# A change to a kernel

A Trainium2 kernel in raw Bass. Each change is traced through the code before it is run; then its result is given, and at the end why.

## The inputs

From the reference program:

~~~python
kernel_name = 'mk_adaln_d1_jaxref_r4_8db7de'
~~~

The reference program's inputs, by name, type and shape:

~~~text
L0_attn_in_features: float32 [8, 512, 256]
L0_attn_q_proj_weight: float32 [256, 256]
L0_attn_k_proj_weight: float32 [256, 256]
L0_attn_v_proj_weight: float32 [256, 256]
L0_attn_o_proj_weight: float32 [256, 256]
L0_ffn_ln_g: float32 [256]
L0_ffn_ln_b: float32 [256]
L0_ffn_wq: float32 [256, 256]
L0_ffn_wk: float32 [256, 256]
L0_ffn_wv: float32 [256, 256]
L0_ffn_wo: float32 [256, 256]
L0_ffn_gate_w: float32 [8, 256]
L0_ffn_w1: float32 [8, 256, 1024]
L0_ffn_b1: float32 [8, 1024]
L0_ffn_w2: float32 [8, 1024, 256]
L0_ffn_b2: float32 [8, 256]
L0_c: float32 [8, 256]
L0_wmod: float32 [256, 1536]
~~~

## The kernel

This version passes the check below. Parts that the changes do not touch are left out, as marked.

~~~python
from contextlib import ExitStack
import numpy as np
import concourse.bass as bass
from concourse import mybir
F32 = mybir.dt.float32
BF16 = mybir.dt.bfloat16
I32 = mybir.dt.int32
ALU = mybir.AluOpType
ACT = mybir.ActivationFunctionType
AX_X = mybir.AxisListType.X
P = 128
LN_EPS = 1e-5
GATE_MIN = 0.25
NEWTON = 3
GUESS_STEPS = 3
# ... lines 16 to 21 stand in the diff
M_PARTS = 3
SLICES = 8
# ... lines 24 to 26 left out
BLANK_SLICES = ((3, 7), (6, 7))
TILES = 2
TILE_ROWS = 64
PASSES = (2, 1)
MAX_ROW = 61
ONES_DMAS = 18
UNIT_HEADS = 8
GROUP = 4
BATCHES = 8
LOOPS = BATCHES - 2
UNITS = ((0, 1), (2, 3, 4, 5))
T_STEPS = 4
VALUES_SLOT = (3, 1)
ROWS_AFTER = 2
NORMALISE_AFTER = 3
TURN_SLOT = 1
NEWTON_PIECE = 3 + GUESS_STEPS
# ... lines 44 to 47 left out
    first = head_at(k) * TILES // GROUP * TILE_ROWS
    return slice(first, first + TILE_ROWS)
def column_of(a, g, i, k):
    per = GROUP // TILES
    return (g % (UNIT_HEADS // GROUP) * PASSES[a] + i) * per + head_at(k) % per
PIECES = {"ffn_sum": 2, "expert_in": 2, "expert_out": 4}
# ... lines 54 to 82 stand in the diff
                    else:
# ... lines 84 to 112 stand in the diff
def place_at(plan, ats, items):
    for at, item in zip(ats, items, strict=True):
        plan.setdefault(at, []).extend(in_pieces(*item) if item[0] in PIECES else [item])
def steps_of_attention(off, a):
    return [(off, a, s) for s in range(T_STEPS * HEADS[a] // GROUP)]
def layernorm_items(off, n):
    return [("layernorm", off, n, piece) for piece in range(LN_PIECES)]
def place_norm(plan, ats, off, n):
    place_at(plan, ats, layernorm_items(off, n))
def features_items(off, n):
    return [("to_features", off, n, c) for c in range(2)]
def v_items(a, off):
    return [("v", off, a, t) for t in range(T_STEPS)]
def qk_items(a, off):
    return [("qk", off, a, t, oc, half) for t in range(2) for oc in range(2) for half in range(2)]
def out_items(off):
    return [("attention_out", off, t) for t in range(T_STEPS)]
def place_experts(plan, off, at):
# ... lines 131 to 133 left out
    for j, start in ((0, at + 4 * SLOTS), (1, at + 8 * SLOTS)):
# ... lines 135 to 142 left out
        if j == 0:
            items.append(("load_expert_in", off, 1))
        place_at(plan, (start + 2, start + 2 * SLOTS), [("expert_out", off, j, k) for k in range(2)])
# ... lines 146 to 178 stand in the diff
    place(beside, 7, [("bias_part", 0, 0), ("bias_columns", 0)])
    place_at(beside, (11, 13), [("head_features", 1, 0, 0), ("head_features", 1, 0, 1)])
# ... lines 181 to 198 left out
    place(beside, n1 + 36, [("stacks", 1, 3)])
    place_experts(beside, 0, n1 + 15)
# ... lines 201 to 208 stand in the diff
    place_at(beside, (11, 13), [("head_features", 1, 0, 0), ("head_features", 1, 0, 1)])
    place_at(beside, (15, 17, 19, 23), out_items(1))
# ... lines 211 to 218 left out
    for u, at in zip(UNITS[1], (88, 103, 135, 167), strict=True):
# ... lines 220 to 222 left out
    place(beside, n1 + 48, [("load_gate", 1), ("load_expert_in", 1, 0), ("load_expert_out", 1, 0)])
# ... lines 224 to 232 stand in the diff
        return ["scores%d" % ((GROUP * item[3] + item[4]) % 3)]
# ... lines 234 to 242 left out
BANKS = ("scores0", "scores1", "scores2", "max0", "max1", "max2", "out", "side")
# ... lines 244 to 247 left out
        count = dict.fromkeys(BANKS, 0)
        unfinished = set()
        assert len(set(items)) == len(items)
        for item in items:
# ... lines 252 to 266 left out
        for bank in BANKS:
            begun[bank] += turns * count[bank]
    return fills, per_loop
def build(nc, x, wq1, wk1, wv1, wo1, ln_g, ln_b, wq2, wk2, wv2, wo2, w1, b1, w2, b2, c, wmod, out):
    _, S, D = x.shape
    E, _, F = w1.shape
    T = S // P
    C = D // P
    FT = F // P
# ... lines 276 to 279 left out
    q_dram = [nc.dram_tensor("q_parts0", (2, SLICES, D, S), BF16, kind="Internal").ap(),
              nc.dram_tensor("q_parts1", (2, C, SLICES, P, S), BF16, kind="Internal").ap()]
    k_dram = [nc.dram_tensor("k_parts0", (2, SLICES, D, S), BF16, kind="Internal").ap(),
              nc.dram_tensor("k_parts1", (2, C, SLICES, P, S), BF16, kind="Internal").ap()]
    mod_dram = nc.dram_tensor("mod_rows", (BATCHES, 4 * D), F32, kind="Internal").ap()
    with ExitStack() as ctx:
# ... lines 286 to 289 left out
        def sem(name):
            return ctx.enter_context(nc.semaphore(name))
        region = {b: psum("bank_" + b, [P, 512])[:, :] for b in BANKS}
        outb, side = region["out"], region["side"]
        ident = sb("ident", [P, P])
        causal = sb("causal", [P, S])
        zeros = sb("zeros", [P, P], BF16)
        q_stack = [sb("q_stack%d" % n, [P, UNIT_HEADS, S], BF16) for n in range(3)]
        k_stack = [sb("k_stack%d" % n, [P, UNIT_HEADS, S], BF16) for n in range(3)]
        probs = [sb("probs%d" % n, [P, GROUP, S]) for n in range(2)]
        v_tile = [sb("v_tile%d" % a, [P, T, HEADS[a], WIDTH[a] + 1]) for a in range(2)]
        w_qkv = [[sb("w%s%d" % (n, a), [P, C, D]) for n in "qkv"] for a in range(2)]
        w_o = [sb("wo%d" % a, [P, C, D]) for a in range(2)]
# ... lines 303 to 307 left out
        x1 = sb("x1", [P, T, D])
        x_res = sb("x_res", [P, T, D])
        normed = [sb("normed%d" % n, [P, T, D]) for n in range(2)]
        ffn_x = normed[1]
        ffn_xT_next = sb("ffn_xT_next", [P, C, S])
        ffn_xT = sb("ffn_xT", [P, C, S])
        act_T = sb("act_T", [P, C, S])
        parts = [sb("parts%s" % n, [P, 3, C, S], BF16) for n in "qk"]
# ... lines 316 to 327 left out
        mod_bc = sb("mod_bc", [P, 3, D])
        gb_bc = sb("gb_bc", [P, D])
        b2_bc = sb("b2_bc", [P, 2, D])
        mod_T = sb("mod_T", [P, 2 * C, BATCHES])
        mod_cur = sb("mod_cur", [P, 2 * C])
        b1_T = sb("b1_T", [P, E * FT])
        b1_cur = sb("b1_cur", [P, 2, FT])
        lng_T = sb("lng_T", [P, C])
        lnb_T = sb("lnb_T", [P, C])
        stats = sb("stats", [P, 3, T, 6])
        mean_var = sb("mean_var", [P, 3, T, 2])
        rstd = sb("rstd", [P, 3, T])
        root = sb("root", [P, 3, 2, T])
        c_T = sb("c_T", [P, C, BATCHES])
        silu = sb("silu", [P, 3, C, BATCHES])
# ... lines 343 to 345 left out
        mod_row = hidden_T[0:BATCHES, 0:4, :]
# ... lines 347 to 351 left out
        stage_w = [stage(w_in, C * D * i, (C, D)) for i in range(4)]
        stage_w2 = [stage(w_out, C * D * i, (C, D)) for i in range(2)]
        stage_b1 = stage(w_out, 2 * C * D, (1, P))[:, 0, :]
        stage_mod = probs[0][:, :, :].rearrange("p a s -> p (a s)")[:, 0:C * 768].rearrange("p (c n) -> p c n", c=C)
        stage_mod2 = probs[1][:, :, :].rearrange("p a s -> p (a s)")[:, 0:C * 768].rearrange("p (c n) -> p c n", c=C)
        filled = {b: sem("filled_" + b) for b in BANKS}
# ... lines 358 to 371 stand in the diff
        ones_in = sem("ones_in")
# ... lines 373 to 377 left out
        x_kept = sem("x_kept")
# ... lines 379 to 382 left out
        normed_made = [sem("normed_made%d" % n) for n in range(3)]
# ... lines 384 to 386 left out
        parts_stored = [sem("parts_stored%d" % a) for a in range(2)]
        stack_loaded = [sem("stack_loaded%d" % u) for u in range(6)]
# ... lines 389 to 394 left out
        ffn_scaled = sem("ffn_scaled")
        ffn_x_made = sem("ffn_x_made")
# ... lines 397 to 399 left out
        w_out_loaded = sem("w_out_loaded")
# ... lines 401 to 406 stand in the diff
            if value > 0:
# ... lines 408 to 416 stand in the diff
                             if i[0] not in PIECES or i[-1] == PIECES[i[0]] - 1]
                for turn in range(LOOPS if name == "loop" else 1):
                    for item in items:
                        if item[0] in share:
                            fs = [(bank, turn * per_loop[bank] + n) for bank, n in filled_by(name, item)]
                            share[item[0]](item[1] + turn + (LOOPS if name == "after" else 0), fs, *item[2:])
# ... lines 423 to 426 left out
        def buffer_of(u, b):
            if (b == 0 and u < 2 or b == BATCHES - 1 and u >= 2):
                return (u + 1) % 3
            return u % 3
# ... lines 431 to 444 left out
        def unit_of(a, h):
            return UNITS[a][h // UNIT_HEADS]
# ... lines 447 to 452 stand in the diff
            for j in range(2):
                sp.sem_inc(y_stored[j], 1)
            sp.sem_inc(y_made, 1)
            def load_x(b, f):
                wait(sp, normed_made[0], T * b)
                sp.dma_start(x_in[:, :, :], x[b].rearrange("(t p) d -> p t d", p=P)).then_inc(x_loaded, 16)
            def load_residual(b, f):
                wait(sp, x1_made, T * b)
# ... lines 461 to 466 stand in the diff
                wait(sp, y_made, 2 * b + 1)
                sp.dma_start(gb_bc[:, :], mod_dram[b, 3 * D:4 * D].partition_broadcast(P)).then_inc(gate_loaded, 16)
                for j in range(2):
                    sp.dma_start(b2_bc[:, j, :], b2[(b * 2 + j) % E].partition_broadcast(P)).then_inc(gate_loaded, 16)
            hidden_fill = {}
            def expert_in(b, f, j, n):
# ... lines 473 to 478 stand in the diff
                    bank, _ = hidden_fill[0]
                    wait(sp, filled[bank], number(hidden_fill[0]) + 1)
# ... lines 481 to 486 stand in the diff
                if half == 0:
                    return
                wait(sp, split_made[a], 8 * b + 2 * (2 * t + oc) + 2)
                dram = (q_dram, k_dram)[t][a][b % 2]
                dst = dram[:, oc * P:(oc + 1) * P, :] if a == 0 else dram[oc]
                dst = dst.rearrange("i p s -> p i s")
                for at, (part, n, again) in zip(FIRST_SLICES[a], (Q_COPIES, K_COPIES)[t], strict=True):
                    src = parts[t][:, part:part + 1, oc, :].broadcast_to([P, n, S]) if again else parts[t][:, part:part + n, oc, :]
# ... lines 495 to 517 stand in the diff
                per, at = GROUP // TILES, column_of(a, g, PASSES[a] - 1, 0)
                wait(sp, max_split[a], 4 * groups * b + 4 * g + 4)
                for m in range(M_PARTS):
                    dst = q_stack[buffer_of(u, b)][MAX_ROW + m:P:TILE_ROWS, at:at + per, :]
                    sp.dma_start(dst.rearrange("p h (q t) -> p (h q) t", t=P), max_parts[:, g % 2, m, :]).then_inc(max_stored[a][g % 2], 16)
            def expert_out(b, f, j, k):
                if k == 0:
                    return
# ... lines 526 to 544 stand in the diff
                for i in range(2):
# ... lines 546 to 548 left out
                for oc in range(C):
                    dst = q_dram[1][n, oc, BLANK_SLICES[1][0]:SLICES].rearrange("i p s -> p i s")
                    sp.dma_start(dst, blank[:, 0:2, :]).then_inc(ones_in, 16)
            for n in range(3):
                for t in range(TILES):
# ... lines 554 to 568 stand in the diff
        def _(pool):
            pool.memset(ident[:, :], 0.0).then_inc(const_made, 1)
# ... lines 571 to 614 left out
            def scores(b, f, a, s, k):
# ... lines 616 to 621 left out
                pool.affine_select(out=tile, in_=tile, compare_op=ALU.is_ge, fill=0.0, base=0,
# ... lines 623 to 629 stand in the diff
                    pool.tensor_tensor(ffn_x[:, t, :], ffn_x[:, t, :], mod_bc[:, 2, :], ALU.add).then_inc(ffn_x_made, 1)
            def attention_out(b, f, t):
# ... lines 632 to 656 left out
            def newton_step(b, n, part):
# ... lines 658 to 665 left out
                elif part % 4 == 2:
                    ins = pool.tensor_scalar(t, t, 1.5, None, ALU.add)
# ... lines 668 to 680 stand in the diff
                if t == 0 and oc == 0 and half == 0:
                    other, count = previous(a, b)
                    wait(act, parts_stored[other], 16 * copies * count)
# ... lines 684 to 692 left out
            def to_features(b, f, n, cc):
                if n == 0:
                    return
# ... lines 696 to 703 stand in the diff
                q0 = (s % T) * P if CAUSAL[a] else 0
# ... lines 705 to 745 left out
            def bias_columns(b, f):
                for j in range(2):
                    e = (b * 2 + j) % E
                    nc.scalar.activation(b1_cur[:, j, :], b1_T[:, e * FT:(e + 1) * FT], ACT.Copy).then_inc(b1_made, 1)
            def keep_v(b, f):
                wait(act, values_done[1], steps_of[1] * b)
# ... lines 752 to 802 stand in the diff
            def to_features(b, f, n, cc):
# ... lines 804 to 967 left out
            def expert_out(b, f, j, k, part):
# ... lines 969 to 974 left out
                for ft in range(2 * part, 2 * part + 2):
                    ins = pe.matmul(region[bank][:, 0:D], hidden_T[:, ft, k * P:(k + 1) * P],
# ... lines 977 to 990 stand in the diff
                    wait(dve, rstd_made[n], ROOT_STEPS * b + part)
# ... lines 992 to 995 left out
# ... lines 996 to 1001 stand in the diff
# ... lines 1002 to 1017 left out
                elif piece > NEWTON_PIECE:
                    half = piece - NEWTON_PIECE - 1
# ... lines 1020 to 1025 stand in the diff
            def to_features(b, f, n, cc):
# ... lines 1027 to 1094 left out
            def expert_out(b, f, j, k):
                (bank, _), = f
                wait(dve, filled[bank], number(f[0]) + 1)
# ... lines 1098 to 1136 stand in the diff
            dve.wait_ge(gate_step, 7)
# ... lines 1138 to 1154 stand in the diff
_OUTS = [((8, 512, 256), "float32")]
def kernel(**inputs):
# ... lines 1157 to 1160 left out
    for name in _INS:
        a = np.ascontiguousarray(inputs[name])
        arrays[f"in_{name}_dram"] = a
        args.append(nc.dram_tensor(f"in_{name}_dram", a.shape, mybir.dt.from_np(a.dtype), kind="ExternalInput").ap())
    for i, (shape, dtype) in enumerate(_OUTS):
        dt = mybir.dt.from_np(np.dtype(dtype))
        args.append(nc.dram_tensor(f"out_{i}_dram", shape, dt, kind="ExternalOutput").ap())
# ... lines 1168 to 1170 left out
~~~

## The check

Each version is built for the chip and then run in the instruction-level simulator with its race detector on. The run must end, and the outputs must be finite and agree with the reference within bounds. A version can fail by a data race, a semaphore race, a deadlock, NaN or inf, wrong values, a read of memory that it has not written, or a refusal by the build. The simulator fills memory that was never written with NaN and refuses most reads of bytes that still belong to an earlier tile.

## Change 1, to the kernel above

~~~diff
--- before.py
+++ after.py
@@ -16,6 +16,7 @@
 ROOT_STEPS = GUESS_STEPS + 1 + 4 * NEWTON
 MASKED = -1e30
 LEAD = 8
+FIRST_LEAD = 7
 HEADS = (16, 32)
 WIDTH = (16, 8)
 CAUSAL = (True, False)
@@ -54,29 +55,37 @@
 SLOTS = GROUP
 def in_pieces(*item):
     return [(*item, part) for part in range(PIECES[item[0]])]
-def attention(main, lead, beside, handed=(), hand_on=None):
+def one_each(steps):
+    return [(step,) for step in steps]
+def attention(main, lead, beside, handed=(), hand_on=None, rows_after=(ROWS_AFTER, ROWS_AFTER), sooner={}):
     out, waiting = [], {}
     for at, item in handed:
         waiting.setdefault(at, []).append(item)
+    def later(at, item):
+        at = sooner.get(item, at)
+        if at is not None:
+            waiting.setdefault(at, []).append(item)
     count = max(len(main), len(lead))
     early = set()
     for p in range(count):
-        for half in (range(2), range(2, SLOTS)):
-            for k in half:
-                if p < len(main):
+        steps = lead[p] if p < len(lead) else ()
+        for h, half in enumerate((range(2), range(2, SLOTS))):
+            if p < len(main):
+                for k in half:
                     out.append(("scores", *main[p], k))
-            for k in half:
-                if p < len(lead) and k not in early:
-                    out.append(("maxima", *lead[p], k))
-                early.discard(k)
+            if len(steps) == 2:
+                out += [("maxima", *steps[h], k) for k in range(GROUP)]
+            elif steps:
+                out += [("maxima", *steps[0], k) for k in half if k not in early]
+            early.difference_update(half)
             ready = [item for k in half for item in waiting.pop((p, k), [])]
             out += sorted(ready, key=lambda item: item[0] != "values")
             for k in half:
                 for item in beside.pop(p * SLOTS + k, []):
                     if item[0] == "maxima_early":
-                        if p + 1 < len(lead):
+                        if p + 1 < len(lead) and lead[p + 1]:
                             early.add(item[1])
-                            out.append(("maxima", *lead[p + 1], item[1]))
+                            out.append(("maxima", *lead[p + 1][0], item[1]))
                     elif item[0] == "values_early":
                         early.add("values")
                         out.append(("values", *main[p]))
@@ -84,29 +93,28 @@
                         out.append(item)
         if p < len(main):
             off, a, s = main[p]
-            at = (p + 1, VALUES_SLOT[a])
             if "values" in early:
                 early.discard("values")
             else:
-                waiting.setdefault(at, []).append(("values", *main[p]))
+                later((p + 1, VALUES_SLOT[a]), ("values", *main[p]))
             if s % T_STEPS == T_STEPS - 1:
                 half = p * 2 + 2 + VALUES_SLOT[a] // 2 + 1
-                waiting.setdefault((half // 2, half % 2 * 2 + 1), []).append(("sums_out", *main[p]))
-        if p < len(main):
-            off, a, s = main[p]
-            if s % T_STEPS == T_STEPS - 1:
-                waiting.setdefault((p + NORMALISE_AFTER, TURN_SLOT), []).append(("normalise", off, a, s // T_STEPS))
-        if p < len(lead) and lead[p][2] % GROUP == GROUP - 1:
-            waiting.setdefault((p + ROWS_AFTER, TURN_SLOT), []).append(("max_rows", lead[p][0], lead[p][1], lead[p][2] // GROUP))
+                later((half // 2, half % 2 * 2 + 1), ("sums_out", *main[p]))
+                later((p + NORMALISE_AFTER, TURN_SLOT), ("normalise", off, a, s // T_STEPS))
+        for off, a, s in steps:
+            if s % GROUP == GROUP - 1:
+                later((p + rows_after[a], TURN_SLOT), ("max_rows", off, a, s // GROUP))
     for p, k in sorted(waiting):
         if hand_on is None:
             out += waiting[p, k]
         else:
-            hand_on += [((p - count, k), (i[0], i[1] - 1, *i[2:])) for i in waiting[p, k]]
+            hand_on += [((p - count, k), i) for i in waiting[p, k]]
     for slot in sorted(beside):
         assert slot >= count * SLOTS
         out += [item for item in beside[slot] if not item[0].endswith("_early")]
     return out
+def turn_on(handed):
+    return sorted((at, (i[0], i[1] - 1, *i[2:])) for at, i in handed)
 def place(plan, at, items, every=1):
     for n, item in enumerate(items):
         plan.setdefault(at + n * every, []).append(item)
@@ -146,33 +154,51 @@
         if j == 0:
             plan[start + 2 * SLOTS].append(("load_expert_out", off, 1))
 def sections():
-    start = [("load_x", 0), *layernorm_items(0, 0)]
-    before = [("load_mod", 0), *features_items(0, 0), ("load_x", 1)]
-    before += v_items(0, 0) + qk_items(0, 0)
-    before += [("stacks", 0, 0), ("stacks", 0, 1), *layernorm_items(1, 0), *features_items(1, 0),
-               ("load_residual", 0), ("load_gate", 0)]
-    ahead = steps_of_attention(0, 0) + steps_of_attention(1, 0)
-    before += attention([], ahead[:LEAD], {})
+    norm = layernorm_items(0, 0)
+    start = [("load_x", 0), *norm[:NEWTON_PIECE + 1]]
+    norm_1, qk_0 = layernorm_items(1, 0), qk_items(0, 0)
+    first = [*norm[NEWTON_PIECE + 1:], ("load_x", 1), *features_items(0, 0)]
+    for n, item in enumerate(qk_0):
+        first.append(item)
+        if n == 7:
+            first.append(("stacks", 0, 0))
+        first += norm_1[n - 3:n - 2] if 3 <= n < 7 else norm_1[4:NEWTON_PIECE + 1] if n == 7 else []
+    second = v_items(0, 0)
+    before = [("stacks", 0, 1)]
     beside = {}
-    place_at(beside, range(1, 17, 2), qk_items(0, 1))
+    place(beside, 1, norm_1[NEWTON_PIECE + 1:])
+    place_at(beside, (5, 7), features_items(1, 0))
+    place(beside, 8, [("load_residual", 0), ("load_mod", 0)])
+    place_at(beside, (17, 21, 25), qk_items(0, 1)[:3])
+    ahead = one_each(steps_of_attention(0, 0) + steps_of_attention(1, 0))
+    early = []
+    before += attention([], ahead[:FIRST_LEAD], beside, hand_on=early, sooner={("max_rows", 0, 0, 0): (4, 1)})
+    beside = {}
+    place_at(beside, (1, 5, 9, 13, 17), qk_items(0, 1)[3:])
     place(beside, 18, [("stacks", 1, 0)])
-    place(beside, 36, [("stacks", 1, 1)])
+    place(beside, 38, [("stacks", 1, 1)])
     place_at(beside, (67, 67, 69, 69), v_items(0, 1))
-    place(beside, 76, [("head_features", 0, 0, 0), ("head_features", 0, 0, 1)])
-    place_at(beside, (78, 78, 80, 80), out_items(0))
-    place(beside, 82, [("load_residual", 1)])
-    place_norm(beside, (82, 82, 83, 83, 83, 83, 83, 84, 85), 0, 1)
-    place(beside, 86, [("ffn_input", 0, 0), ("ffn_input", 0, 1), ("load_mod", 1)])
-    place(beside, 93, features_items(0, 1))
-    place_norm(beside, (89, 89, 90, 90, 90, 90, 90, 91, 92), 0, 2)
-    place(beside, 96, features_items(0, 2))
-    place_at(beside, (98, 98, 100, 100), v_items(1, 0))
-    place_at(beside, (103, 103, 106, 106, 109, 109, 111, 111), qk_items(1, 0))
-    place(beside, 114, [("stacks", 0, 2), ("stacks", 0, 3), ("keep_v", 0), ("keep_x", 0)])
-    first = []
-    before += attention(steps_of_attention(0, 0) + steps_of_attention(1, 0), ahead[LEAD:], beside, hand_on=first)
-    before += attention([], steps_of_attention(0, 1)[:LEAD], {}, hand_on=first)
-    first = sorted((at, (i[0], i[1] + 1, *i[2:])) for at, i in first)
+    place_at(beside, (72, 72), [("head_features", 0, 0, 0), ("head_features", 0, 0, 1)])
+    place_at(beside, (75, 75, 77, 77), out_items(0))
+    place(beside, 82, [("load_residual", 1), ("load_gate", 0)])
+    place_norm(beside, (77, 79, 79, 80, 80, 80, 80, 85, 86), 0, 1)
+    place_norm(beside, (87, 88, 88, 89, 89, 89, 89, 93, 94), 0, 2)
+    place(beside, 91, [("load_mod", 1)])
+    place_at(beside, (95, 97), features_items(0, 2))
+    place_at(beside, (99, 101, 103, 105, 107, 109, 111, 113), qk_items(1, 0))
+    place(beside, 113, [("stacks", 0, 2)])
+    place_at(beside, (115, 117, 118, 119), v_items(1, 0))
+    place_at(beside, (121, 123), features_items(0, 1))
+    place(beside, 124, [("keep_v", 0), ("keep_x", 0)])
+    place(beside, 126, [("stacks", 0, 3)])
+    first_2 = steps_of_attention(0, 1)[:LEAD]
+    ahead = ahead[FIRST_LEAD:]
+    ahead += [()] * (30 - len(ahead)) + [tuple(first_2[0:2]), tuple(first_2[2:4])]
+    handed = []
+    before += attention(steps_of_attention(0, 0) + steps_of_attention(1, 0), ahead, beside, early, handed,
+                        rows_after=(1, ROWS_AFTER), sooner={("normalise", 0, 0, 3): (17, 3), ("max_rows", 0, 1, 0): None})
+    before += attention([], [tuple(first_2[4:6]), tuple(first_2[6:8])], {1: [("max_rows", 0, 1, 0)]}, hand_on=handed)
+    handed.sort()
     n1 = SLOTS * T_STEPS * HEADS[1] // GROUP
     beside = {}
     place(beside, 0, [("load_x", 2), ("load_expert_in", 0, 0), ("load_expert_out", 0, 0), ("stacks", 0, 4)])
@@ -201,8 +227,8 @@
     place(beside, n1 + 64, [("load_gate", 1)])
     ahead = steps_of_attention(0, 1)[LEAD:] + steps_of_attention(2, 0) + steps_of_attention(1, 1)[:LEAD]
     left = []
-    loop = attention(steps_of_attention(0, 1) + steps_of_attention(2, 0), ahead, beside, first, left)
-    assert first == sorted(left)
+    loop = attention(steps_of_attention(0, 1) + steps_of_attention(2, 0), one_each(ahead), beside, handed, left)
+    assert handed == turn_on(left)
     beside = {}
     place(beside, 0, [("stacks", 0, 4), ("load_expert_in", 0, 0), ("load_expert_out", 0, 0)])
     place(beside, 7, [("bias_part", 0, 0), ("bias_columns", 0)])
@@ -224,9 +250,9 @@
     place(beside, n1 + 56, [("bias_part", 1, 0), ("bias_columns", 1)])
     place_experts(beside, 1, 2 * n1 + 3)
     ahead = steps_of_attention(0, 1)[LEAD:] + steps_of_attention(1, 1)
-    after = attention(steps_of_attention(0, 1) + steps_of_attention(1, 1), ahead, beside, first)
+    after = attention(steps_of_attention(0, 1) + steps_of_attention(1, 1), one_each(ahead), beside, handed)
     after = [item for item in after if item != ("keep_x", 2)]
-    return (("start", start), ("before", before), ("loop", loop), ("after", after))
+    return (("start", start), ("first", first), ("second", second), ("before", before), ("loop", loop), ("after", after))
 def banks_of(item):
     kind = item[0]
     if kind == "scores":
@@ -358,14 +384,19 @@
         drained = {b: sem("drained_" + b) for b in BANKS}
         const_made = sem("const_made")
         small_in = sem("small_in")
+        first_in = sem("first_in")
         weights_in = sem("weights_in")
+        ffn_weights_in = sem("ffn_weights_in")
         mod_in = sem("mod_in")
+        gates_in = sem("gates_in")
+        affine_in = sem("affine_in")
         silu_step = sem("silu_step")
         silu_exp = sem("silu_exp")
         pro_filled = sem("pro_filled")
         pro_drained = sem("pro_drained")
         gate_step = sem("gate_step")
         mod_rows_made = sem("mod_rows_made")
+        mod_cols_made = sem("mod_cols_made")
         mod_stored = sem("mod_stored")
         perm_done = sem("perm_done")
         ones_made = sem("ones_made")
@@ -401,6 +432,7 @@
         b1_made = sem("b1_made")
         y_made = sem("y_made")
         y_stored = [sem("y_stored%d" % j) for j in range(2)]
+        main_names = ("before", "loop", "after")
         def number(fill):
             return fill[1]
         def wait(eng, semaphore, value):
@@ -408,9 +440,9 @@
                 eng.wait_ge(semaphore, value)
         def filled_by(name, item):
             return fills[name, item] if (name, item) in fills else fills[name, (*item, 0)]
-        def walk(eng, share, in_pieces=False, start=False):
+        def walk(eng, share, names, in_pieces=False):
             for name, items in plan:
-                if (name == "start") != start:
+                if name not in names:
                     continue
                 if not in_pieces:
                     items = [i[:-1] if i[0] in PIECES else i for i in items
@@ -447,6 +479,20 @@
         stack_dmas = [4 + 4, 4 + 4, 2 + 2, 2 + 2, 2 + 2, 2 + 2]
         copies = 4 * len(Q_COPIES)
         steps_of = [T * h // GROUP for h in HEADS]
+        def load_stack(eng, b, u, dram, stack, rows):
+            a = 0 if u in UNITS[0] else 1
+            at = u % 2 * UNIT_HEADS
+            per = GROUP // TILES
+            columns = UNIT_HEADS // TILES * PASSES[a]
+            src = dram[0][b % 2] if a == 0 else dram[1][b % 2, (u - 2) // 2]
+            src = src.rearrange("i (d h) s -> (i d) h s", d=WIDTH[a])[:, at:at + UNIT_HEADS, :]
+            src = src.rearrange("(i r) (g t k) s -> t i r g (k s)", r=TILE_ROWS, t=TILES, k=per)
+            for t in range(TILES):
+                dst = stack[buffer_of(u, b)][t * TILE_ROWS:(t + 1) * TILE_ROWS, 0:columns, :]
+                dst = dst.rearrange("r (g i k) s -> r g i (k s)", i=PASSES[a], k=per)
+                for i in range(PASSES[a]):
+                    eng.dma_start(dst[0:rows, :, i, :], src[t][i][0:rows]).then_inc(stack_loaded[u], 16)
+        products = TILE_ROWS - P // SLICES
         block = ctx.enter_context(nc.Block())
         @block.sync
         def _(sp):
@@ -461,6 +507,8 @@
                 sp.dma_start(x_again[:, :, :], x[b].rearrange("(t p) d -> p t d", p=P)).then_inc(residual_loaded, 16)
             def load_mod(b, f):
                 wait(sp, ffn_x_made, T * b)
+                if b == 0:
+                    sp.wait_ge(mod_stored, 16)
                 sp.dma_start(mod_bc[:, :, :].rearrange("p v d -> p (v d)"),
                              mod_dram[b, 0:3 * D].partition_broadcast(P)).then_inc(mod_loaded, 16)
             def load_gate(b, f):
@@ -473,6 +521,9 @@
                 hidden_fill[0] = f[0]
             def load_expert_in(b, f, j):
                 e = (b * 2 + j) % E
+                if b == 0 and j == 0:
+                    sp.wait_ge(pro_drained, 9)
+                    sp.wait_ge(perm_done, 4)
                 if j == 0:
                     wait(sp, y_made, 2 * b + 1)
                 else:
@@ -481,6 +532,9 @@
                 sp.dma_start(w_in[:, :, :], w1[e].rearrange("(c p) n -> p c n", p=P)).then_inc(w_in_loaded, 16)
             def load_expert_out(b, f, j):
                 e = (b * 2 + j) % E
+                if b == 0 and j == 0:
+                    sp.wait_ge(pro_drained, 9)
+                    sp.wait_ge(perm_done, 4)
                 wait(sp, y_made, 2 * b + j + 1)
                 sp.dma_start(w_out[:, :, :], w2[e].rearrange("(f p) n -> p f n", p=P)).then_inc(w_out_loaded, 16)
             def qk(b, f, a, t, oc, half):
@@ -495,23 +549,13 @@
                     sp.dma_start(dst[:, at:at + n, :], src).then_inc(parts_stored[a], 16)
             def stacks(b, f, u):
                 a = 0 if u in UNITS[0] else 1
-                d = WIDTH[a]
-                buf = buffer_of(u, b)
                 wait(sp, parts_stored[a], 16 * copies * (b + 1))
                 wait(sp, *buffer_free(u, b))
-                at = u % 2 * UNIT_HEADS
-                per = GROUP // TILES
-                columns = UNIT_HEADS // TILES * PASSES[a]
-                products = TILE_ROWS - P // SLICES
-                for dram, stack, rows in ((q_dram, q_stack, TILE_ROWS), (k_dram, k_stack, products)):
-                    src = dram[0][b % 2] if a == 0 else dram[1][b % 2, (u - 2) // 2]
-                    src = src.rearrange("i (d h) s -> (i d) h s", d=d)[:, at:at + UNIT_HEADS, :]
-                    src = src.rearrange("(i r) (g t k) s -> t i r g (k s)", r=TILE_ROWS, t=TILES, k=per)
-                    for t in range(TILES):
-                        dst = stack[buf][t * TILE_ROWS:(t + 1) * TILE_ROWS, 0:columns, :]
-                        dst = dst.rearrange("r (g i k) s -> r g i (k s)", i=PASSES[a], k=per)
-                        for i in range(PASSES[a]):
-                            sp.dma_start(dst[0:rows, :, i, :], src[t][i][0:rows]).then_inc(stack_loaded[u], 16)
+                if b == 0 and u == 0:
+                    sp.wait_ge(ones_in, 16 * ONES_DMAS)
+                load_stack(sp, b, u, q_dram, q_stack, TILE_ROWS)
+                if b or u:
+                    load_stack(sp, b, u, k_dram, k_stack, products)
             def max_rows(b, f, a, g):
                 groups = HEADS[a] // GROUP
                 u = unit_of(a, g * GROUP)
@@ -526,19 +570,9 @@
                 wait(sp, y_made, 2 * b + j + 2)
                 half = out[b].rearrange("(j t p) d -> j p t d", j=2, p=P)[j]
                 sp.dma_start(half, y_out[:, j, :, :]).then_inc(y_stored[j], 16)
-            walk(sp, {"load_x": load_x}, start=True)
-            with nc.allow_non_contiguous_dma("a few kilobytes"):
-                for cc in range(C):
-                    sp.dma_start(c_T[:, cc, :], c[:, cc * P:(cc + 1) * P].rearrange("b p -> p b")).then_inc(small_in, 16)
-                sp.dma_start(lng_T[:, :], ln_g.rearrange("(c p) -> p c", p=P)).then_inc(small_in, 16)
-                sp.dma_start(lnb_T[:, :], ln_b.rearrange("(c p) -> p c", p=P)).then_inc(small_in, 16)
-            sp.dma_start(stage_mod, wmod[:, 0:768].rearrange("(c p) n -> p c n", p=P)).then_inc(mod_in, 16)
-            sp.dma_start(stage_mod2, wmod[:, 768:1536].rearrange("(c p) n -> p c n", p=P)).then_inc(mod_in, 16)
-            sp.dma_start(stage_b1[0:E * FT, :], b1.rearrange("e (f p) -> (e f) p", p=P)).then_inc(weights_in, 16)
+            walk(sp, {"load_x": load_x}, ("start",))
             for i, w in enumerate((wq1, wk1, wv1, wo1)):
-                sp.dma_start(stage_w[i], w.rearrange("(c p) n -> p c n", p=P)).then_inc(weights_in, 16)
-            for w, st in ((wq2, stage_w2[0]), (wk2, stage_w2[1]), (wv2, w_qkv[1][2][:, :, :]), (wo2, w_o[1][:, :, :])):
-                sp.dma_start(st, w.rearrange("(c p) n -> p c n", p=P)).then_inc(weights_in, 16)
+                sp.dma_start(stage_w[i], w.rearrange("(c p) n -> p c n", p=P)).then_inc(first_in if i < 2 else weights_in, 16)
             sp.wait_ge(ones_made, 2)
             for n in range(2):
                 src = blank[:, 0:2, :]
@@ -554,15 +588,12 @@
                     rows = slice((t + 1) * TILE_ROWS - P // SLICES, (t + 1) * TILE_ROWS)
                     sp.dma_start(k_stack[n][rows, :, :], ones.unsqueeze(1).broadcast_to([P // SLICES, UNIT_HEADS, S]))\
                       .then_inc(ones_in, 16)
-            sp.wait_ge(mod_rows_made, 6)
+            walk(sp, {"load_x": load_x, "qk": qk, "stacks": stacks}, ("first",))
+            sp.wait_ge(mod_rows_made, 4)
             sp.dma_start(mod_dram[:, :], mod_row[:, :, :].rearrange("b v d -> b (v d)")).then_inc(mod_stored, 16)
-            sp.wait_ge(mod_stored, 16)
-            sp.wait_ge(pro_drained, 9)
-            sp.wait_ge(perm_done, 4)
-            sp.wait_ge(ones_in, 16 * ONES_DMAS)
             walk(sp, {"load_x": load_x, "load_residual": load_residual, "load_mod": load_mod, "load_gate": load_gate,
                       "load_expert_in": load_expert_in, "load_expert_out": load_expert_out, "qk": qk,
-                      "stacks": stacks, "max_rows": max_rows, "expert_in": expert_in, "expert_out": expert_out})
+                      "stacks": stacks, "max_rows": max_rows, "expert_in": expert_in, "expert_out": expert_out}, main_names)
             for j in range(2):
                 sp.wait_ge(y_stored[j], 16 * BATCHES + 1)
         @block.gpsimd
@@ -623,7 +654,7 @@
                                    pattern=[[0, GROUP], [1, P]], channel_multiplier=-1).then_inc(masked_made, 1)
             def ffn_input(b, f, half):
                 for t in range(2 * half, 2 * half + 2):
-                    wait(pool, normed_made[1], T * b + t + 1)
+                    wait(pool, normed_made[1], T * (b - 1) + t + 1)
                     pool.tensor_tensor(ffn_x[:, t, :], normed[1][:, t, :], mod_bc[:, 1, :], ALU.mult).then_inc(ffn_scaled, 1)
                 for t in range(2 * half, 2 * half + 2):
                     wait(pool, ffn_scaled, T * b + t + 1)
@@ -668,13 +699,32 @@
                 else:
                     ins = pool.tensor_tensor(y, t, y, ALU.mult)
                 ins.then_inc(rstd_made[n], 1)
-            walk(pool, {"layernorm": layernorm}, start=True)
+            walk(pool, {"layernorm": layernorm, "qk": qk}, ("start", "first"))
             walk(pool, {"layernorm": layernorm, "qk": qk, "max_rows": max_rows, "scores": scores, "ffn_input": ffn_input, "bias_part": bias_part,
-                        "attention_out": attention_out, "expert_out": expert_out})
+                        "attention_out": attention_out, "expert_out": expert_out}, main_names)
         @block.scalar
         def _(act):
-            act.wait_ge(small_in, 64)
+            with nc.allow_non_contiguous_dma("a few kilobytes"):
+                for cc in range(C):
+                    act.dma_start(c_T[:, cc, :], c[:, cc * P:(cc + 1) * P].rearrange("b p -> p b")).then_inc(small_in, 16)
+            mod_cols = wmod.rearrange("(c p) n -> p c n", p=P)
+            act.dma_start(stage_mod[:, :, 0:512], mod_cols[:, :, 0:512]).then_inc(mod_in, 16)
+            act.wait_ge(small_in, 16 * C)
             nc.scalar.activation(silu[:, 0, :, :], c_T[:, :, :], ACT.Exp, scale=-1.0).then_inc(silu_exp, 1)
+            act.dma_start(stage_mod[:, :, 512:768], mod_cols[:, :, 512:768]).then_inc(gates_in, 16)
+            act.dma_start(stage_mod2, mod_cols[:, :, 768:1536]).then_inc(gates_in, 16)
+            act.dma_start(stage_b1[0:E * FT, :], b1.rearrange("e (f p) -> (e f) p", p=P)).then_inc(ffn_weights_in, 16)
+            for w, st in ((wq2, stage_w2[0]), (wk2, stage_w2[1]), (wv2, w_qkv[1][2][:, :, :]), (wo2, w_o[1][:, :, :])):
+                act.dma_start(st, w.rearrange("(c p) n -> p c n", p=P)).then_inc(ffn_weights_in, 16)
+            def stacks(b, f, u):
+                if b or u:
+                    return
+                wait(act, parts_stored[0], 16 * copies)
+                act.wait_ge(ones_in, 16 * ONES_DMAS)
+                load_stack(act, b, u, k_dram, k_stack, products)
+                with nc.allow_non_contiguous_dma("a few kilobytes"):
+                    act.dma_start(lng_T[:, :], ln_g.rearrange("(c p) -> p c", p=P)).then_inc(affine_in, 16)
+                    act.dma_start(lnb_T[:, :], ln_b.rearrange("(c p) -> p c", p=P)).then_inc(affine_in, 16)
             def qk(b, f, a, t, oc, half):
                 (bank, n), = f
                 wait(act, filled[bank], number(f[0]) + 1)
@@ -696,8 +746,11 @@
                 (bank, _), = f
                 wait(act, filled[bank], number(f[0]) + 1)
                 if n == 1:
+                    next_fill[0] = f[0]
                     nc.scalar.activation(ffn_xT_next[:, cc, :], region[bank], ACT.Copy).then_inc(drained[bank], 1)
                 else:
+                    if b == 0 and cc == 0:
+                        act.wait_ge(affine_in, 32)
                     nc.scalar.activation(act_T[:, cc, :], region[bank], ACT.Identity, bias=lnb_T[:, cc:cc + 1],
                                          scale=lng_T[:, cc:cc + 1]).then_inc(drained[bank], 1)
             def scores(b, f, a, s, k):
@@ -752,51 +805,40 @@
                 nc.scalar.activation(v_tile[1][:, :, :, 0:WIDTH[1]], v_next[:, :, :, :], ACT.Copy).then_inc(v_kept, 1)
             def ffn_sum(b, f, mc):
                 sum_fill[0] = f[0]
-            sum_fill = {}
+            sum_fill, next_fill = {}, {}
             def keep_x(b, f):
                 if sum_fill:
                     bank, _ = sum_fill[0]
                     wait(act, drained[bank], number(sum_fill[0]) + 1)
+                if next_fill:
+                    bank, _ = next_fill[0]
+                    wait(act, drained[bank], number(next_fill[0]) + 1)
                 nc.scalar.activation(ffn_xT[:, :, :], ffn_xT_next[:, :, :], ACT.Copy).then_inc(x_kept, 1)
+            walk(act, {"qk": qk, "stacks": stacks, "v": v}, ("first", "second"))
             walk(act, {"bias_columns": bias_columns, "keep_v": keep_v, "keep_x": keep_x, "ffn_sum": ffn_sum,
                        "qk": qk, "v": v, "to_features": to_features, "scores": scores, "sums_out": sums_out,
-                       "head_features": head_features, "expert_in": expert_in, "gelu_table": gelu_table, "gelu": gelu})
+                       "head_features": head_features, "expert_in": expert_in, "gelu_table": gelu_table, "gelu": gelu}, main_names)
         @block.tensor
         def _(pe):
             pe.wait_ge(const_made, 7)
             for k in range(4):
                 pe.matmul(outb[:, k * P:(k + 1) * P], zeros[:, :], zeros[:, :], start=True, stop=True)
-            maxb = (region["max0"], region["max1"])
-            pe.wait_ge(weights_in, 16 * 9)
-            n = 0
-            for i in range(4):
+            def turn_weight(i, bank):
                 for ic in range(C):
-                    if n >= 2:
-                        pe.wait_ge(pro_drained, n - 1)
                     for oc in range(C):
-                        ins = pe.transpose(maxb[n % 2][:, oc * P:(oc + 1) * P], stage_w[i][:, oc, ic * P:(ic + 1) * P],
+                        ins = pe.transpose(bank[:, ic * D + oc * P:ic * D + (oc + 1) * P], stage_w[i][:, oc, ic * P:(ic + 1) * P],
                                            ident[:, :])
-                    ins.then_inc(pro_filled, 1)
-                    n += 1
-            pe.wait_ge(pro_drained, n - 1)
-            pe.transpose(maxb[0][:, 0:E * FT], stage_b1[0:E * FT, :], ident[0:E * FT, 0:E * FT]).then_inc(pro_filled, 1)
-            pe.wait_ge(mod_in, 32)
+                ins.then_inc(pro_filled, 1)
+            pe.wait_ge(first_in, 32)
+            turn_weight(0, region["max0"])
+            turn_weight(1, region["max1"])
+            pe.wait_ge(mod_in, 16)
             pe.wait_ge(silu_step, 3)
-            stages = (stage_mod, stage_mod2)
-            for bank, lo, hi in ((region["scores0"], 512, 768), (region["scores1"], 768, 1280), (region["max2"], 1280, 1536)):
-                st, o = (stages[0], 0) if hi <= 768 else (stages[1], 768)
-                for cc in range(C):
-                    ins = pe.matmul(bank[0:BATCHES, 0:hi - lo], silu[:, 0, cc, :], st[:, cc, lo - o:hi - o],
-                                    start=(cc == 0), stop=(cc == C - 1))
-                ins.then_inc(pro_filled, 1)
             for k in range(2 * C):
                 for cc in range(C):
-                    ins = pe.matmul(region["side"][:, k * BATCHES:(k + 1) * BATCHES], stages[0][:, cc, k * P:(k + 1) * P],
+                    ins = pe.matmul(region["scores1"][:, k * BATCHES:(k + 1) * BATCHES], stage_mod[:, cc, k * P:(k + 1) * P],
                                     silu[:, 0, cc, :], start=(cc == 0), stop=(cc == C - 1))
             ins.then_inc(pro_filled, 1)
-            pe.wait_ge(pro_drained, 9)
-            pe.wait_ge(mod_rows_made, 6)
-            pe.wait_ge(perm_done, 4)
             def start_fill(f):
                 bank, _ = f
                 wait(pe, drained[bank], number(f))
@@ -977,14 +1019,32 @@
                                     w_out[:, ft, :], start=(ft == 0), stop=(ft == FT - 1))
                 if part == 3:
                     ins.then_inc(filled[bank], 1)
+            walk(pe, {"to_features": to_features_noted, "qk": qk}, ("first",), in_pieces=True)
+            pe.wait_ge(weights_in, 32)
+            turn_weight(2, region["max2"])
+            turn_weight(3, region["scores0"])
+            pe.wait_ge(ffn_weights_in, 16 * 5)
+            pe.transpose(region["scores2"][:, 0:E * FT], stage_b1[0:E * FT, :], ident[0:E * FT, 0:E * FT]).then_inc(pro_filled, 1)
+            pe.wait_ge(pro_drained, 6)
+            walk(pe, {"v": v}, ("second",), in_pieces=True)
+            pe.wait_ge(gates_in, 32)
+            pe.wait_ge(mod_cols_made, 2)
+            for bank, lo, hi in ((region["max0"], 512, 768), (region["max1"], 768, 1280), (region["scores1"], 1280, 1536)):
+                st, o = (stage_mod, 0) if hi <= 768 else (stage_mod2, 768)
+                for cc in range(C):
+                    ins = pe.matmul(bank[0:BATCHES, 0:hi - lo], silu[:, 0, cc, :], st[:, cc, lo - o:hi - o],
+                                    start=(cc == 0), stop=(cc == C - 1))
+                ins.then_inc(pro_filled, 1)
+            pe.wait_ge(pro_drained, 9)
+            pe.wait_ge(mod_rows_made, 4)
+            pe.wait_ge(perm_done, 4)
             walk(pe, {"to_features": to_features_noted, "qk": qk, "v": v, "maxima": maxima,
                       "max_rows": max_rows, "scores": scores, "values": values, "normalise": normalise_noted,
                       "head_features": head_features, "attention_out": attention_out, "ffn_sum": ffn_sum,
-                      "expert_in": expert_in, "expert_out": expert_out}, in_pieces=True)
+                      "expert_in": expert_in, "expert_out": expert_out}, main_names, in_pieces=True)
         @block.vector
         def _(dve):
             v = nc.vector
-            maxb = (region["max0"], region["max1"])
             def first_guess(b, n, part):
                 a, y, t = root[:, n, 0, :], rstd[:, n, :], root[:, n, 1, :]
                 if part:
@@ -996,6 +1056,14 @@
                 else:
                     ins = v.tensor_scalar(y.bitcast(I32), t.bitcast(I32), -1.0, float(0x5F3759DF), ALU.mult, ALU.add)
                 ins.then_inc(rstd_made[n], 1)
+            def scale_and_modulate(half):
+                for t in range(2 * half, 2 * half + 2):
+                    v.scalar_tensor_tensor(out=ffn_x[:, t, :], in0=x1[:, t, :], scalar=mean_var[:, 1, t, 0:1],
+                                           in1=mod_bc[:, 1, :], op0=ALU.subtract, op1=ALU.mult).then_inc(ffn_scaled, 1)
+                for t in range(2 * half, 2 * half + 2):
+                    wait(dve, ffn_scaled, t + 1)
+                    v.scalar_tensor_tensor(out=ffn_x[:, t, :], in0=ffn_x[:, t, :], scalar=rstd[:, 1, t:t + 1],
+                                           in1=mod_bc[:, 2, :], op0=ALU.mult, op1=ALU.add).then_inc(ffn_x_made, 1)
             def layernorm(b, f, n, piece):
                 src = (x_in, x1, ffn_x)[n]
                 if n == 0 and piece == 0:
@@ -1020,6 +1088,9 @@
                     if half == 0:
                         wait(dve, rstd_made[n], ROOT_STEPS * (b + 1))
                     dst = normed[n % 2]
+                    if n == 1 and b == 0:
+                        scale_and_modulate(half)
+                        return
                     for t in range(2 * half, 2 * half + 2):
                         v.tensor_scalar(dst[:, t, :], src[:, t, :], mean_var[:, n, t, 0:1], rstd[:, n, t:t + 1],
                                         ALU.subtract, ALU.mult).then_inc(normed_made[n], 1)
@@ -1098,39 +1169,44 @@
                 if k == 0:
                     wait(dve, y_stored[j], 16 * b + 1)
                 v.tensor_tensor(y_out[:, j, k, :], region[bank][:, 0:D], gb_bc[:, :], ALU.mult).then_inc(drained[bank], 1)
-            walk(dve, {"layernorm": layernorm}, start=True)
+            walk(dve, {"layernorm": layernorm}, ("start",))
             dve.wait_ge(silu_exp, 1)
             v.tensor_scalar(silu[:, 1, :, :], silu[:, 0, :, :], 1.0, None, ALU.add).then_inc(silu_step, 1)
             dve.wait_ge(silu_step, 1)
             v.reciprocal(silu[:, 2, :, :], silu[:, 1, :, :]).then_inc(silu_step, 1)
             dve.wait_ge(silu_step, 2)
             v.tensor_tensor(silu[:, 0, :, :], silu[:, 2, :, :], c_T[:, :, :], ALU.mult).then_inc(silu_step, 1)
-            n = 0
-            for i in range(4):
+            d = WIDTH[0]
+            for i, bank in enumerate((region["max0"], region["max1"])):
+                dve.wait_ge(pro_filled, i + 1)
                 for ic in range(C):
-                    dve.wait_ge(pro_filled, n + 1)
-                    src = maxb[n % 2][:, 0:D]
-                    if i < 2:
-                        d = WIDTH[0]
-                        v.tensor_copy(w_qkv[0][i][:, ic, :].rearrange("p (d h) -> p h d", d=d),
-                                      src.rearrange("p (h d) -> p h d", d=d)).then_inc(pro_drained, 1)
-                    else:
-                        dst = w_qkv[0][2] if i == 2 else w_o[0]
-                        v.tensor_copy(dst[:, ic, :], src).then_inc(pro_drained, 1)
-                    n += 1
-            dve.wait_ge(pro_filled, n + 1)
-            v.tensor_copy(b1_T[:, :], maxb[0][:, 0:E * FT]).then_inc(pro_drained, 1)
+                    v.tensor_copy(w_qkv[0][i][:, ic, :].rearrange("p (d h) -> p h d", d=d),
+                                  bank[:, ic * D:(ic + 1) * D].rearrange("p (h d) -> p h d", d=d)).then_inc(pro_drained, 1)
+            dve.wait_ge(pro_filled, 3)
+            cols = region["scores1"][:, 0:2 * C * BATCHES].rearrange("p (k b) -> p k b", b=BATCHES)
+            v.tensor_copy(mod_T[:, 0:C, :], cols[:, 0:C, :]).then_inc(mod_cols_made, 1)
+            v.tensor_scalar(mod_T[:, C:2 * C, :], cols[:, C:2 * C, :], 1.0, None, ALU.add).then_inc(mod_cols_made, 1)
+            dve.wait_ge(mod_cols_made, 2)
+            walk(dve, {"layernorm": layernorm, "to_features": to_features, "qk": qk}, ("first",))
+            for i, bank, dst in ((2, region["max2"], w_qkv[0][2]), (3, region["scores0"], w_o[0])):
+                dve.wait_ge(pro_filled, i + 2)
+                for ic in range(C):
+                    v.tensor_copy(dst[:, ic, :], bank[:, ic * D:(ic + 1) * D]).then_inc(pro_drained, 1)
+            dve.wait_ge(pro_filled, 6)
+            v.tensor_copy(b1_T[:, :], region["scores2"][:, 0:E * FT]).then_inc(pro_drained, 1)
+            dve.wait_ge(ffn_weights_in, 16 * 5)
             d = WIDTH[1]
             for t in range(2):
                 for ic in range(C):
                     v.tensor_copy(w_qkv[1][t][:, ic, :].rearrange("p (c d h) -> p c h d", c=C, d=d),
                                   stage_w2[t][:, ic, :].rearrange("p (c h d) -> p c h d", c=C, d=d)).then_inc(perm_done, 1)
-            dve.wait_ge(pro_filled, n + 4)
-            for k, src in ((0, region["scores0"][0:BATCHES, 0:D]), (1, region["max2"][0:BATCHES, 0:D])):
+            dve.wait_ge(pro_filled, 9)
+            gates = ((0, region["max0"][0:BATCHES, 0:D]), (1, region["scores1"][0:BATCHES, 0:D]))
+            for k, src in gates:
                 v.tensor_scalar(gate_tmp[:, k, 0, :], src, 0.0, 2.0, ALU.is_ge, ALU.mult).then_inc(gate_step, 1)
                 v.tensor_scalar(gate_tmp[:, k, 1, :], src, -1.0, None, ALU.mult).then_inc(gate_step, 1)
             dve.wait_ge(gate_step, 4)
-            for k, src in ((0, region["scores0"][0:BATCHES, 0:D]), (1, region["max2"][0:BATCHES, 0:D])):
+            for k, src in gates:
                 v.tensor_tensor(gate_tmp[:, k, 1, :], src, gate_tmp[:, k, 1, :], ALU.max).then_inc(gate_step, 1)
             dve.wait_ge(gate_step, 6)
             v.tensor_scalar(gate_tmp[:, :, 1, :], gate_tmp[:, :, 1, :], GATE_MIN, None, ALU.max).then_inc(gate_step, 1)
@@ -1138,17 +1214,12 @@
             for k, row in ((0, 0), (1, 3)):
                 v.scalar_tensor_tensor(out=mod_row[:, row, :], in0=gate_tmp[:, k, 0, :], scalar=-1.0,
                                        in1=gate_tmp[:, k, 1, :], op0=ALU.add, op1=ALU.mult).then_inc(mod_rows_made, 1)
-            v.tensor_scalar(mod_row[:, 1, :], region["scores1"][0:BATCHES, D:2 * D], 1.0, None, ALU.add).then_inc(mod_rows_made, 1)
-            v.tensor_copy(mod_row[:, 2, :], region["scores1"][0:BATCHES, 0:D]).then_inc(mod_rows_made, 1)
-            dve.wait_ge(pro_filled, n + 5)
-            cols = region["side"][:, 0:2 * C * BATCHES].rearrange("p (k b) -> p k b", b=BATCHES)
-            v.tensor_copy(mod_T[:, 0:C, :], cols[:, 0:C, :]).then_inc(mod_rows_made, 1)
-            v.tensor_scalar(mod_T[:, C:2 * C, :], cols[:, C:2 * C, :], 1.0, None, ALU.add).then_inc(mod_rows_made, 1)
-            dve.wait_ge(mod_rows_made, 6)
+            v.tensor_scalar(mod_row[:, 1, :], region["max1"][0:BATCHES, D:2 * D], 1.0, None, ALU.add).then_inc(mod_rows_made, 1)
+            v.tensor_copy(mod_row[:, 2, :], region["max1"][0:BATCHES, 0:D]).then_inc(mod_rows_made, 1)
             dve.wait_ge(const_made, 7)
             walk(dve, {"layernorm": layernorm, "to_features": to_features, "qk": qk, "maxima": maxima,
                        "max_rows": max_rows, "normalise": normalise, "attention_out": attention_out,
-                       "ffn_sum": ffn_sum, "expert_out": expert_out})
+                       "ffn_sum": ffn_sum, "expert_out": expert_out}, main_names)
 _INS = ["L0_attn_in_features", "L0_attn_q_proj_weight", "L0_attn_k_proj_weight", "L0_attn_v_proj_weight",
         "L0_attn_o_proj_weight", "L0_ffn_ln_g", "L0_ffn_ln_b", "L0_ffn_wq", "L0_ffn_wk", "L0_ffn_wv", "L0_ffn_wo",
         "L0_ffn_w1", "L0_ffn_b1", "L0_ffn_w2", "L0_ffn_b2", "L0_c", "L0_wmod"]
~~~

### Trace

1. Diff in order.
 - Constant `FIRST_LEAD = 7`.
 - `attention`: lead entries become tuples of none, one or two steps, with `rows_after`, `sooner`, and `hand_on` no longer shifting offsets; `turn_on` does the shift.
 - `sections`: new "first" and "second" sections, and batch 0's work reordered.
 - Semaphores `first_in`, `ffn_weights_in`, `gates_in`, `affine_in`, `mod_cols_made`; `walk` filters by names.
 - `load_stack` is factored out.
 - SP: waits on `mod_stored`, `pro_drained`, `perm_done`, `ones_in` move into items.
 - Pool: `ffn_input` counts from b-1.
 - ACT: issues the small, wmod, b1 and second weight loads, plus batch 0's k stack for u=0; new `affine_in` and `next_fill` waits.
 - PE: prologue banks max0, max1, scores1, max2, scores0, scores2.
 - DVE: `scale_and_modulate`, matching drains, `mod_row` from max0, max1, scores1.

2. Schedule arithmetic. The first lead call has count 7, steps s=0..6. Only s=3 ends a group, and `sooner` puts its rows at (4,1), inside 7, so `early` stays empty. The second call has 32 main steps. `ahead[7:]` has 25 entries, padded to 30, then two pairs. Group 1 finishes at p=0 (s=7) and its rows come at (1,1), ahead of main s=4. Pair p=31 holds s=2,3; its max_rows is dropped by `None` and reinserted at slot 1 of the last call, after s=4's maxima. There s=7 at p=1 gives (3,1), handed on as (1,1). The item appears exactly once.

3. Does `assert handed == turn_on(left)` hold? Handed, with absolute offsets: values of (1,0,15) at (0,3); sums_out half 31*2+2+1+1=66, so (33,1), handed as (1,1); normalise (34,1), handed as (2,1); max_rows (0,1,1) at (1,1). The loop's leftovers are the same places with offset one higher, and `turn_on` subtracts one. Both are sorted, so they are equal.

4. Item lists and `strict=True`. LN_PIECES must equal NEWTON_PIECE+3 = 9, as the old nine-entry tuples show; the new tuples have nine each. qk items: 3+5 for batch 1, 8 for a=1. norm_1 supplies pieces 0..3 at n=3..6, 4..6 at n=7, and 7, 8 in `before` from slot 1. Nothing is missing or doubled.

5. `pro_filled`: PE increments for weights 0, 1 (1, 2), columns (3), weights 2, 3 (4, 5), b1 (6), gates (7, 8, 9). DVE waits `i + 1`, 3, `i + 2` with i=2,3 (4, 5), 6, 9. Every number agrees. `pro_drained`: 4 copies, then 4, then 1, totalling 9. PE's wait for 6 covers both v-weight copies before `v`.

6. Does PE's qk in "first" read `w_qkv[0]` without a `pro_drained` wait? DVE copies those weights before it walks "first", and qk needs features that DVE drains later in its FIFO stream. The Trainium skill calls VectorE's queue strict FIFO, so a later drain's completion follows the copies. The features dependency closes it.

7. PSUM reuse. max0 and max1 are rewritten by gates after `pro_drained` 6, past their four drains; scores1 after `mod_cols_made` 2. Main fills start after `mod_rows_made` 4, whose last two increments follow DVE's reads of every gate bank. Could "first" or "second" fills use a bank still holding a turned weight? `banks_of` for to_features, qk and v is left out; the columns' move off `side` fits those fills living in out or side. Not decided by printed lines. Turned width is ic*256+oc*128+128 ≤ 512, one bank.

8. DMA counts. `first_in` 32: two loads. `weights_in` 32: two. `ffn_weights_in` 80: b1 plus four. `gates_in` 32: two. `mod_in` 16: columns 0:512, and PE reads k*P up to 512. `affine_in` 32 is waited for before `act_T`'s first bias read. `small_in` 16*C covers c_T, and DVE inherits it through `silu_exp`. All are full counts, as the semaphore rule for DMA asks.

9. Staging overwritten too early? w_in and w_out are refilled by `load_expert_in` and `load_expert_out` of batch 0, each waiting `pro_drained` 9 and `perm_done` 4. `mod_row` aliases hidden_T; SP's load_mod(0) waits `mod_stored` 16 before the expert weights that hidden_T's first writer needs. The staging in probs is read by PE gates ahead of any scores fill. load_gate(0) at slot 82 also follows load_mod(0) on SP.

10. Batch 0, u=0 stacks. SP sends the q half, ACT the k half, both onto `stack_loaded[0]`, 8 DMAs as in `stack_dmas`. ACT waits `parts_stored[0]` at 16*copies and `ones_in` at 16*18. Can batch 1's increments meet ACT's wait? They need `split_made` beyond batch 0, and so ACT's later drains. No. Item (0,1) in `before` follows SP's own `ones_in` wait.

11. Prologue deadlock? SP's load_x(1) waits `normed_made[0]` 4. DVE supplies it after `pro_filled` 3, needing `first_in` (SP, already issued), `mod_in` (ACT, issued first) and `silu_step` 3 (DVE after "start"). SP's `mod_rows_made` 4 needs PE gates, which need v drained by ACT in "second"; ACT waits there only for stores SP issued in "first". No cycle appears.

12. `scale_and_modulate`, b=0: is mod_bc loaded? No `mod_loaded` wait is printed here, and none in the Pool's `ffn_input` either. x1 comes from attention_out, which applies gate row 0 of the same single DMA, and layernorm's statistics read x1. Attention_out's own wait is left out; this dependency supplies the order. The statistics wait `ROOT_STEPS*(b+1)` precedes rstd. The first loop bumps `ffn_scaled`, the second waits t+1 before the in-place read, so the same-engine hazard is covered. The algebra (x-mean)*scale, then *rstd+shift, equals the old form.

13. Counters afterwards. `normed_made[1]` gains nothing at b=0, hence `T * (b - 1)` for Pool at b=1 waits 1..4. `ffn_x_made` reaches 4, releasing load_mod(1) at slot 91, after pieces at 85 and 86. Other waits on `normed_made[1]` could sit in left-out lines; the printed ones match.

14. Reordered batch 0 work. Attention_out at 75..77 is appended before norm piece 0 at 77. Normalise at (17,3) follows sums_out at (17,1) and precedes head_features at 72. qk(a=1) ends at 113, before stacks (0,2) in the same slot; its maxima begin at slot 120. to_features n=1 now comes at 121 and 123, right before keep_x at 124. keep_x would read ACT's own fresh output, and the new `next_fill` wait on `drained[bank]` closes that.

15. Reuse of the feature buffer by batch 1: v(0,0) now follows qk. PE finishes v before the transposes of batch 1, and DVE drains only after those fill. Matmuls complete in order, so the old readers are done.

16. Weighing. No failing line was found. The riskiest new access is DVE's read of `mod_bc` in `scale_and_modulate`, ordered through x1 and backed by load_mod's `mod_stored` wait. Residual risk lies in left-out aliases such as gate_tmp and in the banks of the early fills. The forecast is a pass.

Verdict before the run: it passes the check (chance of passing: 77 in 100).

### Result

The version passed the check.

## Why change 1 passed

A near version failed with a data race:

~~~text
RaceCondition: Single-core race (core 0)
READ(ffn_xT_next) without proper synchronization with prior op WRITE(ffn_xT_next) which is Activation instruction #190, but this READ is only synchronized with Activation instructions through #188.
Prior Instruction I-4286 : ACT Activation wait:S[filled_side]>=65 out=[dt.float32@ffn_xT_next_set+512:[[1024, 128], [1, 512]]] in=[dt.float32@bank_side_set:[[512, 128], [1, 512]], 0, 1, 0] func=ActivationFunctionType.Copy  update:S[drained_side]++1
[cut]
~~~

From that version to this one:

~~~diff
--- before.py
+++ after.py
@@ -747,4 +747,5 @@
                 wait(act, filled[bank], number(f[0]) + 1)
                 if n == 1:
+                    next_fill[0] = f[0]
                     nc.scalar.activation(ffn_xT_next[:, cc, :], region[bank], ACT.Copy).then_inc(drained[bank], 1)
                 else:
@@ -805,9 +806,12 @@
             def ffn_sum(b, f, mc):
                 sum_fill[0] = f[0]
-            sum_fill = {}
+            sum_fill, next_fill = {}, {}
             def keep_x(b, f):
                 if sum_fill:
                     bank, _ = sum_fill[0]
                     wait(act, drained[bank], number(sum_fill[0]) + 1)
+                if next_fill:
+                    bank, _ = next_fill[0]
+                    wait(act, drained[bank], number(next_fill[0]) + 1)
                 nc.scalar.activation(ffn_xT[:, :, :], ffn_xT_next[:, :, :], ACT.Copy).then_inc(x_kept, 1)
             walk(act, {"qk": qk, "stacks": stacks, "v": v}, ("first", "second"))
~~~

The place most likely to break was the copy in `keep_x`. The change moves `features_items(0, 1)` from slot 93 to slots 121 and 123, and `keep_x` follows at slot 125, since `place` puts `keep_v` at 124 and the next item one slot later. ACT writes `ffn_xT_next` in `to_features` and then reads all of it into `ffn_xT`, so the read comes soon after its own writes.

In the near version `keep_x` had only the `sum_fill` wait, and at batch 0's `keep_x` no `ffn_sum` has come yet, so `sum_fill` is empty and the copy had no wait of its own. The message reports that the read of `ffn_xT_next` was ordered through #188 only, while Activation #190 had written at offset 512, which is the `cc` = 1 half, with `drained_side` incremented. Here `next_fill[0] = f[0]` records that fill, and `wait(act, drained[bank], number(next_fill[0]) + 1)` holds the copy until that increment.

The rule comes from the message, which wants proper synchronization even within one engine. The Trainium skill's VectorE page agrees about a same-engine read after a write, and reports a stale ScalarE accumulator read too. A tensor copy on ScalarE is not measured there.

The kernel before the change had the same unguarded copy. Slots 93 and 94 lay more than twenty slots ahead of `keep_x`, which was fourth in the list placed from 114 and so at 117, and likely later ACT waits in between covered the writes; those lines are partly left out. The simulator's pass says nothing about a chip run of this version, which was not run.

The trace in hindsight. The forecast was right. Step 14 decided it: it found `keep_x` reading ACT's fresh output and closed it with the `next_fill` wait. Step 16 nevertheless ranked `mod_bc` as the riskiest access, where the near run shows `ffn_xT_next`. Two slot numbers are off by one, because `place` advances one slot per item: step 14's `keep_x` is at 125, not 124, and step 9's `load_gate(0)` is at 83, not 82. Neither changes the order that the steps rely on.

Step 11 is false in "ACT waits there only for stores SP issued": in "first" and "second" ACT also waits on `filled[bank]` from PE and on `ones_in`. That widens the cycle search, and the pass settles it.

Steps 7, 12, 13 and 16 rested on left-out lines: `banks_of` for the early fills, the wait in `attention_out`, other users of `normed_made[1]`, and aliases. The pass settles those for the simulator only.

To carry over. When a schedule change brings an engine's copy close behind that engine's own write of the source, check for a wait that covers the last write, since waits that happened to lie in between may have been the only protection before.
